# A change to a kernel

A Trainium2 kernel in raw Bass. Each change is traced through the code before it is run; then its result is given, and at the end why.

## The inputs

From the reference program:

~~~python
kernel_name = 'mk_metaformer_d4_conv_nhwc768_r4_90e6b5'
~~~

The reference program's inputs, by name, type and shape:

~~~text
x: float32 [1, 16, 16, 192]
L0_conv_wq: float32 [12, 16, 192]
L0_conv_bq: float32 [12, 16]
L0_conv_wk: float32 [12, 16, 192]
L0_conv_bk: float32 [12, 16]
L0_conv_wv: float32 [12, 16, 192]
L0_conv_bv: float32 [12, 16]
L0_conv_rel_pos_h: float32 [31, 16]
L0_conv_rel_pos_w: float32 [31, 16]
L0_conv_proj_w: float32 [192, 192]
L0_conv_proj_b: float32 [192]
L0_ffn_Wg: float32 [192, 8]
L0_ffn_W1: float32 [8, 192, 768]
L0_ffn_b1: float32 [8, 768]
L0_ffn_W2: float32 [8, 768, 192]
L0_ffn_b2: float32 [8, 192]
L1_conv_qkv_w: float32 [192, 576]
L1_conv_qkv_b: float32 [576]
L1_conv_proj_w: float32 [192, 192]
L1_conv_proj_b: float32 [192]
L1_conv_rel_pos_h: float32 [63, 16]
L1_conv_rel_pos_w: float32 [63, 16]
L1_ffn_Wr: float32 [192, 8]
L1_ffn_br: float32 [8]
L1_ffn_Wfc: float32 [8, 192, 768]
L1_ffn_bfc: float32 [8, 768]
L1_ffn_Wproj: float32 [8, 768, 192]
L1_ffn_bproj: float32 [8, 192]
L2_conv_qkv_w: float32 [192, 576]
L2_conv_qkv_b: float32 [576]
L2_conv_proj_w: float32 [192, 192]
L2_conv_proj_b: float32 [192]
L2_conv_rel_pos_h: float32 [63, 16]
L2_conv_rel_pos_w: float32 [63, 16]
L2_ffn_ln1_w: float32 [192]
L2_ffn_ln2_w: float32 [192]
L2_ffn_c_attn_w: float32 [576, 192]
L2_ffn_c_proj_w: float32 [192, 192]
L2_ffn_w_g: float32 [8, 192]
L2_ffn_c_fc: float32 [8, 192, 768]
L2_ffn_c_proj_e: float32 [8, 768, 192]
L3_conv_gate_w: float32 [8, 192]
L3_conv_w1: float32 [8, 768, 192]
L3_conv_b1: float32 [8, 768]
L3_conv_w2: float32 [8, 192, 768]
L3_conv_b2: float32 [8, 192]
L3_conv_ws1: float32 [768, 192]
L3_conv_bs1: float32 [768]
L3_conv_ws2: float32 [192, 768]
L3_conv_bs2: float32 [192]
L3_ffn_Wg_s: float32 [1, 192, 384]
L3_ffn_Wu_s: float32 [1, 192, 384]
L3_ffn_Wd_s: float32 [1, 384, 192]
L3_ffn_Wg_r: float32 [8, 192, 384]
L3_ffn_Wu_r: float32 [8, 192, 384]
L3_ffn_Wd_r: float32 [8, 384, 192]
L3_ffn_W_router: float32 [192, 8]
L3_ffn_expert_bias: float32 [8]
~~~

## The kernel

This version passes the check below. Parts that the changes do not touch are left out, as marked.

~~~python
from contextlib import ExitStack
import concourse.bass as bass
from concourse import mybir
F32 = mybir.dt.float32
F32R = mybir.dt.float32r
U32 = mybir.dt.uint32
ALU = mybir.AluOpType
ACT = mybir.ActivationFunctionType
AX = mybir.AxisListType
P = 128
SIDE = 16
T = SIDE * SIDE
TT = T // P
# ... lines 14 to 19 stand in the diff
PAIRS = NH // 2
GROUPS = NH // 4
REL = 2 * SIDE - 1
RELS = 2 * REL
RELW = RELS * NH
RELH = RELW // KC
E = 8
HB = 3
CAP = 64
NEG = -3.0e38
CONST = {}
# ... lines 31 to 36 left out
ATTN = (dict(rel=True, eps=1e-6), dict(rel=True, eps=1e-6), dict(rel=True, eps=1e-6), dict(rel=False, eps=1e-5))
MOE = (
    dict(n=8, act="relu", b=True, rbias=False, over_all=True, cap=False, eps=1e-5),
    dict(n=8, act="gelu_tanh", b=True, rbias=True, over_all=False, cap=False, eps=1e-5),
    dict(n=8, act="gelu", b=False, rbias=False, over_all=False, cap=True, eps=1e-5),
    dict(n=9, act="gelu", b=True, rbias=False, over_all=False, cap=False, eps=1e-6),
    dict(n=9, act="glu", b=False, rbias=True, over_all=False, cap=False, eps=1e-5),
)
BASE = [sum(m["n"] for m in MOE[:i] if not m["cap"]) for i in range(len(MOE) + 1)]
EP = E // 2
SHIFT = (0, 0, 0, 0, 1)
CAP_SLOT = (0, 1, 2, 3, 4, 5, 0, 1)
# ... lines 49 to 54 stand in the diff
        def sb(name, shape, dt=F32):
            return ctx.enter_context(nc.sbuf_tensor(name, shape, dt))
        def sem(name):
            return ctx.enter_context(nc.semaphore(name))
        x = sb("x", [P, TT, C])
        tln = sb("tln", [P, TT, C])
        xb = sb("xb", [P, TT, C])
        stats = sb("stats", [P, TT, 6])
        moments = sb("moments", [P, TT, 2])
# ... lines 64 to 71 stand in the diff
        wproj = sb("wproj", [P, 4, GROUPS, C])
        bqkv = sb("bqkv", [P, 3, 3 * C])
        bproj = sb("bproj", [P, 3, C])
        bq4 = sb("bq4", [P, 3, C])
        bq_col = sb("bq_col", [CH, 3, KC])
        reltab = sb("reltab", [CH, 3, RELH])
        qTs = sb("qTs", [CH, KC, T])
# ... lines 79 to 86 left out
        nmax = sb("nmax", [P, 2, TT, 2])
        rsum = sb("rsum", [P, 2, TT, 2])
        rinv = sb("rinv", [P, 2, TT, 2])
# ... lines 90 to 107 stand in the diff
        top8 = sb("top8", [P, TT, 8])
        top_i = sb("top_i", [P, TT, 8], U32)
        top_f = sb("top_f", [P, TT, 2])
# ... lines 111 to 119 left out
        gT = sb("gT", [E + 1, T])
# ... lines 121 to 123 left out
        xdT = pT[0:CH, 1].rearrange("p t h k -> p t (h k)")
        hplace = smask[:, 0].rearrange("p t h k -> p (t h k)")[:, 0:768]
        hplaceT = hid[:, 0:HB, :].rearrange("p c t -> p (c t)")
        yplace = smask[:, 1].rearrange("p t h k -> p (t h k)")[:, 0:C]
        scratch = nc.dram_tensor("rel_scratch", [3, T, RELW], F32, kind="Internal").ap()
        bank = [ctx.enter_context(nc.psum_tensor(f"bank{i}", [P, 512], F32)) for i in range(8)]
# ... lines 130 to 136 stand in the diff
        mw_in = [sem(f"moe_small_in{i}") for i in range(5)]
        slot_in = [sem(f"expert_weights_in{s}") for s in range(6)]
        rel_out = [sem(f"rel_to_dram{t}") for t in range(TT)]
        rel_in = [sem(f"rel_from_dram{t}") for t in range(TT)]
        y_out = sem("result_out")
        dve_own, pool_own = sem("dve_own"), sem("pool_own")
# ... lines 143 to 149 stand in the diff
        q_rel_ready = sem("q_rel_ready")
        v_psum, v_ready = sem("v_psum"), sem("v_ready")
        kT_psum, kT_dve, kT_act = sem("kT_psum"), sem("kT_dve"), sem("kT_act")
        qT_psum, qT_dve, qT_act = sem("qT_psum"), sem("qT_dve"), sem("qT_act")
        s_psum, nmax_ready, exp_ready = sem("scores_psum"), sem("nmax_ready"), sem("exp_ready")
        rinv_ready, p_ready = sem("rinv_ready"), sem("probs_ready")
        pT_psum, pT_dve, pT_act = sem("pT_psum"), sem("pT_dve"), sem("pT_act")
        o_psum, o_ready = sem("o_psum"), sem("o_ready")
        proj_psum = sem("proj_psum")
        r_psum, negm_ready, expl_ready = sem("router_psum"), sem("neg_logit_max_ready"), sem("exp_logits_ready")
        sel_ready, pos_psum, gates_ready = sem("selection_ready"), sem("positions_psum"), sem("gates_ready")
        gT_psum, gT_ready, b2_psum = sem("gatesT_psum"), sem("gatesT_ready"), sem("b2_psum")
        h_psum, h_ready = sem("hidden_psum"), sem("hidden_ready")
        silu_ready, glu_ready = sem("silu_ready"), sem("glu_ready")
        xT_hi_ready, xT_lo_ready = sem("xT_high_ready"), sem("xT_low_ready")
        w1_hi_ready, w1_lo_ready = sem("w1_high_ready"), sem("w1_low_ready")
        disp_ready, comb_ready = sem("dispatch_ready"), sem("combine_ready")
        xd_psum, xd_act, xd_dve = sem("dispatched_psum"), sem("dispatched_act"), sem("dispatched_dve")
        combT_psum, combT_act, combT_dve = sem("combT_psum"), sem("combT_act"), sem("combT_dve")
        hp_psum, hp_ready = sem("pair_hidden_psum"), sem("pair_hidden_ready")
        hpT_psum, hpT_act, hpT_dve = sem("pair_hiddenT_psum"), sem("pair_hiddenT_act"), sem("pair_hiddenT_dve")
        yp_psum, yp_ready, sum_psum = sem("pair_out_psum"), sem("pair_out_ready"), sem("sum_psum")
        y_psum, acc_done = sem("expert_out_psum"), sem("expert_out_added")
# ... lines 173 to 178 stand in the diff
            step_h, step_w = SIDE * RELW, RELW
            if along == 0:
                first_at, step_h = t * (SIDE // TT) * NH, step_h + NH
            else:
                first_at, step_w = REL * NH, step_w + NH
            return bass.AP(scratch.tensor, i * T * RELW + t * P * RELW + first_at,
# ... lines 185 to 192 left out
        def _(sp):
            def load_expert(m, j, i):
# ... lines 195 to 197 left out
                if m == 2:
                    s = CAP_SLOT[e]
                    if e < 2:
                        sp.wait_ge(y_psum, 2 * (BASE[m] + i - 1))
                    elif e in (4, 5):
                        sp.wait_ge(v_psum, 3)
                    elif e >= 6:
                        sp.wait_ge(yp_psum, 1)
                elif m == 3 and first:
                    sp.wait_ge(yp_psum, EP)
# ... lines 208 to 214 stand in the diff
            def load_attn(i):
                sp.dma_start(wqkv[:, i], a[f"A{i}_wqkv"]).then_inc(aw_in[i], 16)
                sp.dma_start(wproj[:, i], a[f"A{i}_wproj"]).then_inc(aw_in[i], 16)
                if ATTN[i]["rel"]:
                    sp.dma_start(bq_col[:, i], a[f"A{i}_bq"]).then_inc(aw_in[i], 16)
                    sp.dma_start(reltab[:, i], a[f"A{i}_reltab"]).then_inc(aw_in[i], 16)
# ... lines 221 to 227 stand in the diff
                if MOE[m]["b"]:
                    n = MOE[m]["n"]
                    k = (0, 1, None, 2)[m]
                    sp.dma_start(b1[:, k, 0:n * 2 * HB], a[f"M{m}_b1"]).then_inc(mw_in[m], 16)
                    sp.dma_start(b2[0:n, k], a[f"M{m}_b2"]).then_inc(mw_in[m], 16)
            sp.dma_start(x[:, :, :], a["x"].rearrange("(t p) c -> p t c", p=P)).then_inc(x_in, 16)
# ... lines 234 to 240 stand in the diff
                        if n == 2:
                            load_expert(2, 1, 0)
                            load_expert(2, 1, 1)
# ... lines 244 to 248 left out
                        else:
# ... lines 250 to 252 left out
                            sp.dma_start(lnw[:, :, :], a["lnw"]).then_inc(mw_in[2], 16)
                    if ATTN[n]["rel"]:
                        for t in range(TT):
                            sp.wait_ge(rel_dve, TT * n + t + 1)
                            sp.wait_ge(rel_act, TT * n + t + 1)
                            sp.dma_start(scratch[n, t * P:(t + 1) * P, :], relall[:, t].rearrange("p r n -> p (r n)"))\
                                .then_inc(rel_out[t], 16)
                        for t in range(TT):
                            sp.wait_ge(rel_out[t], 16 * (n + 1))
                            if n == 0 and t == 0:
                                sp.wait_ge(rel_out[1], 16)
# ... lines 264 to 285 left out
            sp.wait_ge(acc_done, 2 * BASE[-1])
            sp.dma_start(out.rearrange("(t p) c -> p t c", p=P), x[:, :, :]).then_inc(y_out, 16)
            sp.wait_ge(y_out, 16)
        @block.gpsimd
        def _(pool):
            own = [0]
            def then(ins):
                own[0] += 1
                ins.then_inc(pool_own, 1)
            def ln(n):
                pool.wait_ge(var_ready, n + 1)
                pool.tensor_tensor(rstd[:, :], var_eps[:, :], minus_half[:, :], ALU.pow).then_inc(rstd_ready, 1)
# ... lines 298 to 307 left out
            for t in range(TT):
                at = CONST["onehot"].start + t * 2 * SIDE
                oh = consts[:, at:at + SIDE].unsqueeze(1).broadcast_to([P, NH, SIDE])
                pool.tensor_copy(k_st[:, t, :, HD:HD + SIDE], oh).then_inc(kst_ready, 1)
                at = CONST["rowhot"].start + t * SIDE
                oh = consts[:, at:at + SIDE].unsqueeze(1).broadcast_to([P, NH, SIDE])
                pool.tensor_copy(q_st[:, t, :, HD + SIDE:HD + 2 * SIDE], oh).then_inc(kst_ready, 1)
            def attn(n):
                if n == 1:
                    pool.wait_ge(kT_psum, 3)
                    for t in range(TT):
                        at = CONST["onehot"].start + t * 2 * SIDE + SIDE
# ... lines 320 to 339 left out
            nln = 1
            for kind, n in BLOCKS:
# ... lines 342 to 349 left out
                else:
                    ln(nln)
                    nln += 1
                    if n == 2:
                        pool.wait_ge(gates_ready, n + 1)
                        for t in range(TT):
                            pool.wait_ge(disp_ready, t + 1)
                            pool.tensor_tensor(comb[:, t].rearrange("p (e c) -> p e c", e=E),
                                               disp[:, t].rearrange("p (e c) -> p e c", e=E),
                                               gates[:, t, 0:E].unsqueeze(2).broadcast_to([P, E, CAP]), ALU.mult)\
                                .then_inc(comb_ready, 1)
# ... lines 361 to 373 stand in the diff
                        act.wait_ge(rel_psum, 4 * n + 2 * t + 2)
                        act.activation(relall[:, t, :, NH // 2:NH],
                                       bank[B_REL[2 * t + 1]][:, 0:RELH].rearrange("p (r n) -> p r n", n=NH // 2),
                                       ACT.Copy).then_inc(rel_act, 1)
                if n == 0:
                    act.wait_ge(pool_ready, 4)
                for b in range(3):
                    act.wait_ge(kT_psum, 3 * n + b + 1)
                    act.activation(kT[0:SLOT, 2 * b:2 * b + 2, 0, :],
                                   bank[B_KT[b]][0:SLOT, :].rearrange("p (a t) -> p a t", a=2), ACT.Copy).then_inc(kT_act, 1)
                for b in (0, 2):
                    act.wait_ge(qT_psum, 3 * n + b + 1)
                    act.activation(qT[:, 2 * b:2 * b + 2, :].rearrange("p a t -> p (a t)"), bank[B_QT[b]][:, :], ACT.Copy).then_inc(qT_act, 1)
                def exps(p):
                    for t in range(TT):
                        act.wait_ge(nmax_ready, 2 * (n * PAIRS + p) + t + 1)
                        for h in range(2):
                            src = smask[:, p % 2, t, h] if n == 3 else bank[B_S[p % 2][t]][:, h * T:(h + 1) * T]
# ... lines 392 to 395 left out
                for p in range(PAIRS):
                    act.wait_ge(pT_psum, n * PAIRS + p + 1)
                    act.activation(pT[:, p % 2, 0].rearrange("p h t -> p (h t)"), bank[B_PT[0]][:, :], ACT.Copy).then_inc(pT_act, 1)
                    if p + 2 < PAIRS:
                        exps(p + 2)
                    if p % 2:
                        g = p // 2
                        act.wait_ge(o_psum, n * PAIRS + p + 1)
                        act.activation(oT[:, g, :], bank[B_O[g]][:, 0:T], ACT.Copy).then_inc(o_ready, 1)
            def split(m, j, i):
                s = (i + SHIFT[m]) % 2
                act.wait_ge(slot_in[s], 32 * (j + USED[m][s] + 1))
                for b in range(HB):
                    act.activation(w1_cols(w1_hi, b), w1_cols(w1[s], b), ACT.Copy).then_inc(w1_hi_ready, 1)
            def places():
                act.wait_ge(xd_psum, 1)
                act.activation(xdT[:, 0], bank[B_XD[0]][0:CH, :], ACT.Copy, scale=lnw[:, 1, 0:1]).then_inc(xd_act, 1)
# ... lines 413 to 421 left out
                act.activation(combT[:, 2:4, :].rearrange("p a t -> p (a t)"), bank[B_HT[1]][:, :], ACT.Copy).then_inc(combT_act, 1)
                for ep in range(EP):
                    act.wait_ge(hpT_psum, 2 * ep + 1)
                    act.activation(hplaceT[:, 0:384], bank[B_HT[0]][:, 0:384], ACT.Copy).then_inc(hpT_act, 1)
                    if ep + 1 < EP:
# ... lines 427 to 435 stand in the diff
                if cfg["b"]:
# ... lines 437 to 443 stand in the diff
                        if cfg["act"] == "glu":
                            act.activation(silu_g[:, b, :], bank[B_H[b]][:, 0:T], ACT.Silu).then_inc(silu_ready, 1)
                        elif not cfg["b"]:
                            act.activation(hid[:, 2 * b:2 * b + 2, :].rearrange("p c t -> p (c t)"), bank[B_H[b]][:, :],
                                           FUNC[cfg["act"]]).then_inc(h_ready, 1)
                        else:
                            kb = (0, 1, None, 2)[m]
                            for c in range(2):
                                at = (2 * j + i) * 2 * HB + 2 * b + c
                                ins = act.activation(hid[:, 2 * b + c, :], bank[B_H[b]][:, c * T:(c + 1) * T],
                                                     FUNC[cfg["act"]], bias=b1[:, kb, bass.ds(at, 1)])
# ... lines 455 to 466 stand in the diff
                if cfg["n"] > E:
                    expert(E // 2, 0)
            k = 0
# ... lines 470 to 476 stand in the diff
                    moe(n, k)
                k += 1
        @block.tensor
        def _(pe):
# ... lines 481 to 504 stand in the diff
                    pe.wait_ge(qTs_ready, 2 * (n + 1))
                    for t in range(TT):
                        for h in range(KC):
                            pe.matmul(bank[B_REL[2 * t + h]][:, 0:RELH], qTs[:, h, t * P:(t + 1) * P], reltab[:, n],
# ... lines 509 to 515 stand in the diff
                    pe.wait_ge(kst_ready, 2 * TT)
                    pe.wait_ge(q_rel_ready, 4)
                elif n == 1:
# ... lines 519 to 583 left out
            def places():
# ... lines 585 to 596 left out
                def up(ep):
                    for ab in range(2):
                        s = CAP_SLOT[2 * ep + ab]
                        pe.wait_ge(slot_in[s], 32 * ((USED[2][s] if s < 2 else 0) + (ep == 3) + 1))
                    for b in range(2):
                        for c in range(KC):
                            for ab in range(2):
# ... lines 604 to 610 stand in the diff
                    pe.wait_ge(yp_ready, ep + 1)
                    if ep == 0:
                        pe.wait_ge(combT_act, 1)
# ... lines 614 to 631 left out
                for ep in range(EP):
# ... lines 633 to 646 left out
                    for c in range(2 * HB):
# ... lines 648 to 651 left out
                        for ab in range(2):
                            ins = pe.matmul(bank[B_YP][ab * CAP:(ab + 1) * CAP, 0:C],
                                            hplaceT[:, c * P + ab * CAP:c * P + (ab + 1) * CAP],
                                            w2[CAP_SLOT[2 * ep + ab]][:, c * C:(c + 1) * C],
                                            start=(c == 0), stop=(c == 2 * HB - 1))
                    ins.then_inc(yp_psum, 1)
                add(EP - 1)
# ... lines 659 to 685 stand in the diff
                    for c in range(nc2):
                        if glu:
                            pe.wait_ge(glu_ready, 3 * (2 * j + g - BASE[4]) + c + 1)
                        elif c % 2 == 0:
                            pe.wait_ge(h_ready, 3 * (2 * j + g) + c // 2 + 1)
                        for t in range(TT):
                            ins = pe.matmul(bank[B_Y[t]][:, 0:C], hid[:, c, t * P:(t + 1) * P], w2[s][:, c * C:(c + 1) * C],
                                            start=(c == 0), stop=(c == nc2 - 1))
# ... lines 694 to 699 stand in the diff
                    if cfg["b"]:
                        kb = (0, 1, None, 2)[m]
                        n = cfg["n"]
                        if i == 0:
                            pe.wait_ge(gates_ready, m + 1)
                            for t in range(TT):
                                ins = pe.transpose(bank[B_R][0:n, T + t * P:T + (t + 1) * P], gates[:, t, 0:n], ident)
                            ins.then_inc(gT_psum, 1)
                        else:
                            pe.wait_ge(gT_ready, kb + 1)
# ... lines 710 to 712 left out
                            ins.then_inc(b2_psum, 1)
# ... lines 714 to 718 left out
            nln = 0
            for k, (kind, n) in enumerate(BLOCKS):
                if (kind, n) == ("attn", 3):
                    nln += 1
                x_transposed(k, nln)
                nln += 1
                (attn if kind == "attn" else moe)(n, k)
        @block.vector
        def _(dve):
            own = [0]
            def then(ins):
                own[0] += 1
# ... lines 731 to 737 stand in the diff
                for t in range(TT):
                    then(dve.bn_aggr(moments[:, t, :], stats[:, t, :]))
                settle()
# ... lines 741 to 748 stand in the diff
                heads = "p (h d) -> p h d"
                if ATTN[n]["rel"]:
                    dve.wait_ge(aw_in[n], 96)
                    then(dve.tensor_scalar(bq4[:, n, :], bqkv[:, n, 0:C], scale, None, ALU.mult))
                    dve.wait_ge(qTs_psum, n + 1)
                    for h in range(KC):
                        dve.tensor_scalar(qTs[:, h, :], bank[B_QT0][0:CH, h * T:(h + 1) * T], bq_col[:, n, h:h + 1], None, ALU.add)\
# ... lines 756 to 778 left out
                for t in range(TT):
                    vp = bank[B_V][:, t * C:(t + 1) * C].rearrange(heads, h=NH)
                    if ATTN[n]["rel"]:
                        ins = dve.tensor_tensor(v_st[:, t, :, 0:HD], vp, bqkv[:, n, 2 * C:3 * C].rearrange(heads, h=NH), ALU.add)
# ... lines 783 to 794 left out
                def row_max(p):
                    for t in range(TT):
                        dve.wait_ge(s_psum, 2 * (n * PAIRS + p) + t + 1)
                        s = bank[B_S[p % 2][t]][:, :].rearrange("p (h k) -> p h k", h=2)
                        if n == 3:
                            at = CONST["causal"].start + t * T
# ... lines 801 to 822 left out
                dst = (tln if n == 3 else x)[:, :, :].rearrange("p t c -> p (t c)")
                then(dve.tensor_tensor(dst, bank[B_PROJ][:, 0:TT * C], res, ALU.add))
                settle()
            def split(m, j, i):
                s = (i + SHIFT[m]) % 2
                for b in range(HB):
                    dve.wait_ge(w1_hi_ready, 3 * (2 * j + BASE[m] + i) + b + 1)
                    dve.tensor_tensor(w1_cols(w1_lo, b), w1_cols(w1[s], b), w1_cols(w1_hi, b).bitcast(F32), ALU.subtract)\
                        .then_inc(w1_lo_ready, 1)
# ... lines 832 to 840 stand in the diff
                    dve.wait_ge(mw_in[m], {1: 80, 4: 48}[m])
                    then(dve.tensor_tensor(logits[:, :, :], lp, rbias[:, m // 4], ALU.add))
                else:
                    then(dve.tensor_copy(logits[:, :, :], lp))
                settle()
                for t in range(TT):
                    then(dve.max(top8[:, t, :], logits[:, t, :]))
                settle()
                dve.tensor_scalar(nmax_l[:, :], top8[:, :, 0], -1.0, None, ALU.mult).then_inc(negm_ready, 1)
# ... lines 850 to 857 left out
                for t in range(TT):
                    ins = dve.scalar_tensor_tensor(sel[:, t, :], iota, top_f[:, t, 1:2], first[:, t, :], ALU.is_equal, ALU.add)
# ... lines 860 to 895 left out
                def add(j, i):
                    g = BASE[m] + i
                    for t in range(TT):
                        dve.wait_ge(y_psum, 2 * (2 * j + g) + t + 1)
                        dve.scalar_tensor_tensor(x[:, t, :], bank[B_Y[t]][:, 0:C], gates[:, t, bass.ds(2 * j + i, 1)],
                                                 x[:, t, :], ALU.mult, ALU.add).then_inc(acc_done, 1)
                if cfg["cap"]:
                    then(dve.tensor_tensor(x[:, :, :], x[:, :, :], tln[:, :, :], ALU.add))
                    dve.wait_ge(xd_psum, 1)
                    dve.tensor_scalar(xdT[:, 1], bank[B_XD[1]][0:CH, :], lnw[:, 1, 1:2], None, ALU.mult).then_inc(xd_dve, 1)
# ... lines 906 to 913 left out
                    settle()
                    then(dve.tensor_tensor(x[:, :, :], bank[B_SUM][:, 0:TT * C].rearrange("p (t c) -> p t c", t=TT), x[:, :, :], ALU.add))
                    settle()
                    return
                glu(0, 0)
# ... lines 919 to 930 stand in the diff
                        add(j - 1 + i, 1 - i)
# ... lines 932 to 937 stand in the diff
                else:
                    add(E // 2 - 1, 1)
# ... lines 940 to 946 stand in the diff
                    dve.wait_ge(xn_ready, 2 * nln)
                    ln(nln, tln, 1e-5)
# ... lines 949 to 958 stand in the diff
    def rows(w):
        return np.ascontiguousarray(w.reshape(KC, CH, -1).transpose(1, 0, 2))
    def heads_padded(w):
        p = np.zeros((GROUPS, 4, 32, w.shape[1]), w.dtype)
        p[:, :, :HD] = w.reshape(GROUPS, 4, HD, -1)
        return np.ascontiguousarray(p.reshape(GROUPS, P, -1).transpose(1, 0, 2))
    def rel_table(th, tw, n):
        t = np.zeros((NH // KC, HD, RELS, NH // KC), th.dtype)
        tw = tw[:REL]
        both = np.concatenate([th[:REL], tw if n else tw[::-1]], 0).T
# ... lines 969 to 974 stand in the diff
        n = w.shape[0]
        return np.ascontiguousarray(w.reshape(n, -1, P, C).transpose(0, 2, 1, 3).reshape(n, P, -1))
    def cols(b):
        return np.ascontiguousarray(b.reshape(b.shape[0], -1, P).transpose(2, 0, 1).reshape(P, -1))
    a = {"x": i["x"].reshape(T, C)}
    qkv = [np.concatenate([i[f"L0_conv_w{n}"].reshape(C, C).T for n in "qkv"], 1), i["L1_conv_qkv_w"],
# ... lines 981 to 991 left out
    w1 = [i["L0_ffn_W1"], i["L1_ffn_Wfc"], i["L2_ffn_c_fc"],
          np.concatenate([i["L3_conv_w1"], i["L3_conv_ws1"][None]], 0).transpose(0, 2, 1)]
    w2 = [i["L0_ffn_W2"], i["L1_ffn_Wproj"], i["L2_ffn_c_proj_e"],
          np.concatenate([i["L3_conv_w2"], i["L3_conv_ws2"][None]], 0).transpose(0, 2, 1)]
    gu = [np.concatenate([i[f"L3_ffn_{n}_r"], i[f"L3_ffn_{n}_s"]], 0).reshape(E + 1, C, HB, 1, P) for n in ("Wg", "Wu")]
    w1.append(np.concatenate(gu, 3).reshape(E + 1, C, 2 * HB * P))
# ... lines 998 to 1004 stand in the diff
    a["M3_b1"] = cols(np.concatenate([i["L3_conv_b1"], i["L3_conv_bs1"][None]], 0))
    a["M3_b2"] = np.concatenate([i["L3_conv_b2"], i["L3_conv_bs2"][None]], 0)
    a["lnw"] = np.ascontiguousarray(np.stack([i["L2_ffn_ln1_w"], i["L2_ffn_ln2_w"]], 0).reshape(2, KC, CH).transpose(2, 0, 1))
    c = np.zeros((P, CONST_W), np.float32)
    c[:, CONST["ident"]] = np.eye(P)
    c[:, CONST["earlier"]] = np.triu(np.ones((P, P)), 1)
# ... lines 1011 to 1013 left out
    tok = np.arange(T)
# ... lines 1015 to 1039 left out
~~~

## The check

Each version is built for the chip and then run in the instruction-level simulator with its race detector on. The run must end, and the outputs must be finite and agree with the reference within bounds. A version can fail by a data race, a semaphore race, a deadlock, NaN or inf, wrong values, a read of memory that it has not written, or a refusal by the build. The simulator fills memory that was never written with NaN and refuses most reads of bytes that still belong to an earlier tile. The race detector takes semaphore waits and drains, with what follows from them, as order. Queue order serves between TensorE's matmuls and transposes, except in the row-tile case below; on another engine it does not order a compute instruction's write after an earlier compute instruction's read, whatever the distance. It also counts as data races, when nothing orders them, two engines on one PSUM bank and 32-partition quadrant, reads included; two matmuls from different row tiles of one tiling mode into one bank and quadrant; and two Pool instructions in which different Q7 cores both read or both write the same 16 partitions, the cores being counted from each operand's start partition. A wait on an engine's compute instruction covers its earlier compute instructions. Most reads of SBUF or PSUM bytes last written under another tensor's name are refused, padding included.

## Change 1, to the kernel above

~~~diff
--- before.py
+++ after.py
@@ -14,6 +14,7 @@
 C = 192
 KC = 2
 CH = C // KC
+CR = C - P
 NH = 12
 HD = C // NH
 SLOT = 64
@@ -49,6 +50,7 @@
 USED = ((0, 0), (4, 4), (8, 8), (10, 10), (15, 14))
 FUNC = {"relu": ACT.Relu, "gelu_tanh": ACT.Gelu_apprx_tanh, "gelu": ACT.Gelu, "glu": ACT.Silu}
 BLOCKS = (("attn", 0), ("moe", 0), ("attn", 1), ("moe", 1), ("attn", 2), ("attn", 3), ("moe", 2), ("moe", 3), ("moe", 4))
+LN_WEIGHT = {("attn", 3): 0, ("moe", 2): 1}
 def metaformer_kernel(nc, a, out):
     ctx = ExitStack()
     with ctx:
@@ -64,8 +66,8 @@
         var_eps = sb("var_eps", [P, TT])
         minus_half = sb("minus_half", [P, TT])
         rstd = sb("rstd", [P, TT])
-        xn = sb("xn", [P, TT, C])
-        xT = sb("xT", [CH, KC, T])
+        xn = sb("xn", [P, TT, C + CR])
+        xT = sb("xT", [P, KC, T])
         consts = sb("consts", [P, CONST_W])
         ident = consts[:, CONST["ident"]]
         wqkv = sb("wqkv", [CH, 4, KC, 3 * C])
@@ -90,18 +92,18 @@
         probs = sb("probs", [P, 2, TT, 2, T])
         pT = sb("pT", [P, 2, TT, 2, T])
         oT = sb("oT", [P, GROUPS, T])
-        w1 = [sb(f"w1_{s}", [CH, KC * 768]) for s in range(4)]
+        w1 = [sb(f"w1_{s}", [P, KC * 768]) for s in range(4)]
         w2 = [sb(f"w2_{s}", [P, 2 * HB * C]) for s in range(4)]
         w1 += [wqkv[:, :, :, :].rearrange("p i c n -> p (i c n)")[:, k * KC * 768:(k + 1) * KC * 768] for k in range(2)]
         w2 += [wproj[:, :, :, :].rearrange("p i g n -> p (i g n)")[:, 0:2 * HB * C],
                bqkv[:, :, :].rearrange("p i n -> p (i n)")[:, 0:2 * HB * C]]
-        wr = sb("wr", [CH, 5, KC, E])
+        wr = sb("wr", [P, 5, KC, E])
         rbias = sb("rbias", [P, 2, TT, E])
         b1 = sb("b1", [P, 3, 9 * 2 * HB])
         b2 = sb("b2", [9, 3, C])
         lnw = sb("lnw", [CH, 2, KC])
-        w1_hi, w1_lo = sb("w1_hi", [CH, KC, 768], F32R), sb("w1_lo", [CH, KC, 768], F32R)
-        xT_hi, xT_lo = sb("xT_hi", [CH, KC, T], F32R), sb("xT_lo", [CH, KC, T], F32R)
+        w1_hi, w1_lo = sb("w1_hi", [P, KC, 768], F32R), sb("w1_lo", [P, KC, 768], F32R)
+        xT_hi, xT_lo = sb("xT_hi", [P, KC, T], F32R), sb("xT_lo", [P, T], F32R)
         hid = sb("hid", [P, 2 * HB, T])
         silu_g = sb("silu_g", [P, HB, T])
         logits = sb("logits", [P, TT, E])
@@ -130,7 +132,8 @@
         B_QT0, B_QK, B_REL, B_V = 0, (1, 2), (3, 4, 5, 6), 7
         B_KT, B_QT = (0, 1, 2), (3, 4, 5)
         B_S, B_PT, B_O, B_PROJ = ((6, 7), (0, 1)), (2, 3), (4, 5, 4), 2
-        B_H, B_Y, B_R, B_B2, B_LN = (0, 1, 2), (3, 4), 5, 6, 7
+        B_H, B_Y, B_R, B_B2 = (0, 1, 2), (3, 4), 5, 6
+        B_LN = (7, 6)
         B_XD, B_HP, B_HT, B_YP, B_SUM = (0, 1), ((0, 1), (2, 3)), (5, 6), 7, 4
         x_in, c_in = sem("x_in"), sem("consts_in")
         aw_in = [sem(f"attn_weights_in{i}") for i in range(4)]
@@ -143,7 +146,7 @@
         pool_ready = sem("pool_constants_ready")
         kst_ready = sem("k_onehots_ready")
         var_ready, rstd_ready, xn_ready = sem("var_ready"), sem("rstd_ready"), sem("xn_ready")
-        xT_psum, xT_ready = sem("xT_psum"), sem("xT_ready")
+        xT_psum, xT_act, xT_dve = sem("xT_psum"), sem("xT_act"), sem("xT_dve")
         qTs_psum, qTs_ready = sem("qTs_psum"), sem("qTs_ready")
         qk_psum, qk_ready = sem("qk_psum"), sem("qk_ready")
         rel_psum, rel_dve, rel_act = sem("rel_psum"), sem("rel_copied_dve"), sem("rel_copied_act")
@@ -173,6 +176,8 @@
         def w1_cols(w, b):
             w = w[:, :] if len(w.shape) == 2 else w[:, :, :].rearrange("p k n -> p (k n)")
             return w.rearrange("p (k n) -> p k n", k=KC)[:, :, b * 2 * P:(b + 1) * 2 * P]
+        def ln_bank(t, rows):
+            return bank[B_LN[t]][0:rows, 0:KC * P].rearrange("p (k n) -> p k n", k=KC)
         def split_count(m):
             return m + 1 if m < 2 else m
         def rel_ap(i, t, along):
@@ -208,7 +213,7 @@
                 elif m or not first:
                     sp.wait_ge(y_psum, 2 * (2 * j + BASE[m] + i - 1))
                 n2 = a[f"M{m}_w2"].shape[2]
-                sp.dma_start(w1[s][:, :], a[f"M{m}_w1"][bass.ds(e, 1)].rearrange("a p n -> (a p) n"))\
+                sp.dma_start(w1[s][0:a[f"M{m}_w1"].shape[1], :], a[f"M{m}_w1"][bass.ds(e, 1)].rearrange("a p n -> (a p) n"))\
                     .then_inc(slot_in[s], 16)
                 sp.dma_start(w2[s][:, 0:n2], a[f"M{m}_w2"][bass.ds(e, 1)].rearrange("a p n -> (a p) n"))\
                     .then_inc(slot_in[s], 16)
@@ -221,7 +226,7 @@
                     sp.dma_start(bqkv[:, i], a[f"A{i}_bqkv"].partition_broadcast(P)).then_inc(aw_in[i], 16)
                     sp.dma_start(bproj[:, i], a[f"A{i}_bproj"].partition_broadcast(P)).then_inc(aw_in[i], 16)
             def load_small(m):
-                sp.dma_start(wr[:, m], a[f"M{m}_wr"]).then_inc(mw_in[m], 16)
+                sp.dma_start(wr[0:a[f"M{m}_wr"].shape[0], m], a[f"M{m}_wr"]).then_inc(mw_in[m], 16)
                 if MOE[m]["rbias"]:
                     for t in range(TT):
                         sp.dma_start(rbias[:, m // 4, t], a[f"M{m}_rbias"].partition_broadcast(P)).then_inc(mw_in[m], 16)
@@ -234,7 +239,6 @@
             sp.dma_start(consts[:, :], a["consts"]).then_inc(c_in, 16)
             load_attn(0)
             load_small(0)
-            nrel = 0
             for kind, n in BLOCKS:
                 if kind == "attn":
                     if n < 3:
@@ -361,13 +365,21 @@
         @block.scalar
         def _(act):
             def x_transposed(k, weight):
-                act.wait_ge(xT_psum, k + 1)
+                kind, n = BLOCKS[k]
+                split_too = kind == "moe" and not MOE[n]["cap"]
+                rows = P if split_too else CH
+                for t in range(TT if split_too else 0):
+                    act.wait_ge(xT_psum, TT * k + t + 1)
+                    act.activation(xT_hi[:, :, t * P:(t + 1) * P], ln_bank(t, P), ACT.Copy).then_inc(xT_hi_ready, 1)
+                act.wait_ge(xT_psum, TT * k + 1)
+                if split_too:
+                    act.wait_ge(xT_lo_ready, TT * (split_count(n) - 1) + 1)
+                for c in range(KC if weight is not None else 0):
+                    act.wait_ge(mw_in[2], 32)
+                    ins = act.activation(xT[0:CH, c, 0:P], ln_bank(0, CH)[:, c], ACT.Copy, scale=lnw[:, weight, c:c + 1])
                 if weight is None:
-                    act.activation(xT[:, :, :].rearrange("p k t -> p (k t)"), bank[B_LN][0:CH, :], ACT.Copy).then_inc(xT_ready, 1)
-                else:
-                    act.wait_ge(mw_in[2], 32)
-                    act.activation(xT[:, 0], bank[B_LN][0:CH, 0:T], ACT.Copy, scale=lnw[:, weight, 0:1])
-                    act.activation(xT[:, 1], bank[B_LN][0:CH, T:2 * T], ACT.Copy, scale=lnw[:, weight, 1:2]).then_inc(xT_ready, 1)
+                    ins = act.activation(xT[0:rows, :, 0:P], ln_bank(0, rows), ACT.Copy)
+                ins.then_inc(xT_act, 1)
             def attn(n):
                 if ATTN[n]["rel"]:
                     for t in range(TT):
@@ -427,9 +439,6 @@
                         gelu(ep + 1)
             def moe(m, k):
                 cfg = MOE[m]
-                if not cfg["cap"]:
-                    act.wait_ge(xT_ready, k + 1)
-                    act.activation(xT_hi[:, :, :], xT[:, :, :], ACT.Copy).then_inc(xT_hi_ready, 1)
                 act.wait_ge(negm_ready, m + 1)
                 for t in range(TT):
                     act.activation(expl[:, t, :], logits[:, t, :], ACT.Exp, bias=nmax_l[:, t:t + 1]).then_inc(expl_ready, 1)
@@ -437,7 +446,7 @@
                     act.wait_ge(mw_in[m], {0: 48, 1: 80, 3: 48}[m])
                 def expert(j, i):
                     g = BASE[m] + i
-                    if not (isinstance(j, int) and j + i == 0):
+                    if not (isinstance(j, int) and j == 0):
                         split(m, j, i)
                     for b in range(HB):
                         act.wait_ge(h_psum, 3 * (2 * j + g) + b + 1)
@@ -455,12 +464,13 @@
                             ins.then_inc(h_ready, 1)
                 if cfg["cap"]:
                     return places()
-                for i in range(2):
-                    expert(0, i)
-                    if cfg["b"] and i == 0:
-                        kb = (0, 1, None, 2)[m]
-                        act.wait_ge(gT_psum, kb + 1)
-                        act.activation(gT[0:cfg["n"], :], bank[B_R][0:cfg["n"], T:2 * T], ACT.Copy).then_inc(gT_ready, 1)
+                expert(0, 0)
+                split(m, 0, 1)
+                if cfg["b"]:
+                    kb = (0, 1, None, 2)[m]
+                    act.wait_ge(gT_psum, kb + 1)
+                    act.activation(gT[0:cfg["n"], :], bank[B_R][0:cfg["n"], T:2 * T], ACT.Copy).then_inc(gT_ready, 1)
+                expert(0, 1)
                 with act.Fori(1, E // 2) as j:
                     for i in range(2):
                         expert(j, i)
@@ -470,7 +480,7 @@
             for kind, n in BLOCKS:
                 if kind == "moe" and n != 2:
                     split(n, 0, 0)
-                x_transposed(k, {("attn", 3): 0, ("moe", 2): 1}.get((kind, n)))
+                x_transposed(k, LN_WEIGHT.get((kind, n)))
                 if kind == "attn":
                     attn(n)
                 else:
@@ -481,24 +491,25 @@
             def x_transposed(k, n):
                 if k == 0:
                     pe.wait_ge(c_in, 16)
+                wide = P if BLOCKS[k][0] == "moe" and BLOCKS[k][1] != 2 else CH
                 for t in range(TT):
                     pe.wait_ge(xn_ready, 2 * n + t + 1)
                     for c in range(KC):
-                        ins = pe.transpose(bank[B_LN][0:CH, c * T + t * P:c * T + (t + 1) * P],
-                                           xn[:, t, c * CH:(c + 1) * CH], ident)
-                ins.then_inc(xT_psum, 1)
+                        ins = pe.transpose(bank[B_LN[t]][0:wide, c * P:(c + 1) * P], xn[:, t, c * wide:(c + 1) * wide], ident)
+                    ins.then_inc(xT_psum, 1)
             def attn(n, k):
                 pe.wait_ge(aw_in[n], 96 if ATTN[n]["rel"] else 32)
-                pe.wait_ge(xT_ready, k + 1)
+                pe.wait_ge(xT_act, k + 1)
+                pe.wait_ge(xT_dve, k + 1)
                 if ATTN[n]["rel"]:
                     for h in range(KC):
                         for c in range(KC):
                             ins = pe.matmul(bank[B_QT0][0:CH, h * T:(h + 1) * T], wqkv[:, n, c, h * CH:(h + 1) * CH],
-                                            xT[:, c, :], start=(c == 0), stop=(c == KC - 1))
+                                            xT[0:CH, c, :], start=(c == 0), stop=(c == KC - 1))
                     ins.then_inc(qTs_psum, 1)
                 for t in range(TT):
                     for c in range(KC):
-                        ins = pe.matmul(bank[B_QK[t]][:, 0:2 * C], xT[:, c, t * P:(t + 1) * P], wqkv[:, n, c, 0:2 * C],
+                        ins = pe.matmul(bank[B_QK[t]][:, 0:2 * C], xT[0:CH, c, t * P:(t + 1) * P], wqkv[:, n, c, 0:2 * C],
                                         start=(c == 0), stop=(c == KC - 1))
                     ins.then_inc(qk_psum, 1)
                 if ATTN[n]["rel"]:
@@ -509,7 +520,7 @@
                                       start=True, stop=True).then_inc(rel_psum, 1)
                 for t in range(TT):
                     for c in range(KC):
-                        ins = pe.matmul(bank[B_V][:, t * C:(t + 1) * C], xT[:, c, t * P:(t + 1) * P],
+                        ins = pe.matmul(bank[B_V][:, t * C:(t + 1) * C], xT[0:CH, c, t * P:(t + 1) * P],
                                         wqkv[:, n, c, 2 * C:3 * C], start=(c == 0), stop=(c == KC - 1))
                 ins.then_inc(v_psum, 1)
                 if n == 0:
@@ -604,7 +615,7 @@
                                 e = 2 * ep + ab
                                 ins = pe.matmul(bank[B_HP[ep % 2][b]][ab * CAP:(ab + 1) * CAP, 0:384],
                                                 xdT[:, c, e * CAP:(e + 1) * CAP],
-                                                w1[CAP_SLOT[e]][:, c * 768 + b * 384:c * 768 + (b + 1) * 384],
+                                                w1[CAP_SLOT[e]][0:CH, c * 768 + b * 384:c * 768 + (b + 1) * 384],
                                                 start=(c == 0), stop=(c == KC - 1))
                         ins.then_inc(hp_psum, 1)
                 def add(ep):
@@ -659,27 +670,35 @@
             def moe(m, k):
                 cfg = MOE[m]
                 pe.wait_ge(mw_in[m], {0: 48, 1: 80, 2: 32, 3: 48, 4: 48}[m])
-                pe.wait_ge(xT_ready, k + 1)
-                for t in range(TT):
-                    for c in range(KC):
-                        ins = pe.matmul(bank[B_R][:, t * E:(t + 1) * E], xT[:, c, t * P:(t + 1) * P], wr[:, m, c, :],
-                                        start=(c == 0), stop=(c == KC - 1))
-                ins.then_inc(r_psum, 1)
+                def router():
+                    pe.wait_ge(xT_act, k + 1)
+                    pe.wait_ge(xT_dve, k + 1)
+                    for t in range(TT):
+                        for c in range(KC):
+                            rows = CH if cfg["cap"] else (P, CR)[c]
+                            ins = pe.matmul(bank[B_R][:, t * E:(t + 1) * E], xT[0:rows, c, t * P:(t + 1) * P],
+                                            wr[0:rows, m, c, :], start=(c == 0), stop=(c == KC - 1))
+                    ins.then_inc(r_psum, 1)
                 def expert(j, i):
                     g = BASE[m] + i
                     s = (i + SHIFT[m]) % 2
                     glu = cfg["act"] == "glu"
                     pe.wait_ge(slot_in[s], 32 * (j + USED[m][s] + 1))
-                    if isinstance(j, int) and j == 0 and i == 0:
-                        pe.wait_ge(xT_lo_ready, split_count(m))
+                    very_first = isinstance(j, int) and j == 0 and i == 0
+                    if very_first:
+                        pe.wait_ge(xT_lo_ready, TT * split_count(m))
                     for b in range(HB):
+                        if very_first and b == 1:
+                            router()
                         pe.wait_ge(w1_lo_ready, 3 * (2 * j + g) + b + 1)
                         for c2 in range(2):
                             at = (2 * b + c2) * P
-                            for c in range(KC):
-                                for k, (w, xs) in enumerate(((w1_hi, xT_hi), (w1_hi, xT_lo), (w1_lo, xT_hi))):
-                                    ins = pe.matmul(bank[B_H[b]][:, c2 * T:(c2 + 1) * T], w[:, c, at:at + P], xs[:, c, :],
-                                                    start=(c == 0 and k == 0), stop=(c == KC - 1 and k == 2))
+                            for q, (w, xs) in enumerate(((w1_hi[:, 0, at:at + P], xT_hi[:, 0, :]),
+                                                         (w1_hi[:, 0, at:at + P], xT_lo[:, :]),
+                                                         (w1_hi[:, 1, at:at + P], xT_hi[:, 1, :]),
+                                                         (w1_lo[:, 0, at:at + P], xT_hi[:, 0, :]),
+                                                         (w1_lo[0:CR, 1, at:at + P], xT_hi[0:CR, 1, :]))):
+                                ins = pe.matmul(bank[B_H[b]][:, c2 * T:(c2 + 1) * T], w, xs, start=(q == 0), stop=(q == 4))
                         ins.then_inc(h_psum, 1)
                     pe.wait_ge(acc_done, 2 * (2 * j + g))
                     nc2 = HB if glu else 2 * HB
@@ -694,6 +713,7 @@
                             if c == nc2 - 1:
                                 ins.then_inc(y_psum, 1)
                 if cfg["cap"]:
+                    router()
                     return places()
                 for i in range(2):
                     expert(0, i)
@@ -731,7 +751,7 @@
                 ins.then_inc(dve_own, 1)
             def settle():
                 dve.wait_ge(dve_own, own[0])
-            def ln(n, src, eps, dst=xn):
+            def ln(n, src, eps, dst=xn, twice=False):
                 for t in range(TT):
                     then(dve.bn_stats(stats[:, t, :], src[:, t, :]))
                 settle()
@@ -741,8 +761,29 @@
                 dve.tensor_scalar(var_eps[:, :], moments[:, :, 1], eps, None, ALU.add).then_inc(var_ready, 1)
                 dve.wait_ge(rstd_ready, n + 1)
                 for t in range(TT):
-                    dve.tensor_scalar(dst[:, t, :], src[:, t, :], moments[:, t, 0:1], rstd[:, t:t + 1],
-                                      ALU.subtract, ALU.mult).then_inc(xn_ready, 1)
+                    ins = dve.tensor_scalar(dst[:, t, 0:C], src[:, t, :], moments[:, t, 0:1], rstd[:, t:t + 1],
+                                            ALU.subtract, ALU.mult)
+                    if twice:
+                        ins = dve.tensor_scalar(dst[:, t, C:], src[:, t, P:], moments[:, t, 0:1], rstd[:, t:t + 1],
+                                                ALU.subtract, ALU.mult)
+                    ins.then_inc(xn_ready, 1)
+            def x_transposed(k, weight):
+                kind, n = BLOCKS[k]
+                split_too = kind == "moe" and not MOE[n]["cap"]
+                rows = P if split_too else CH
+                for t in range(TT if split_too else 0):
+                    dve.wait_ge(xT_hi_ready, TT * (split_count(n) - 1) + t + 1)
+                    tok = slice(t * P, (t + 1) * P)
+                    dve.tensor_tensor(xT_lo[:, tok], ln_bank(t, P)[:, 0], xT_hi[:, 0, tok].bitcast(F32), ALU.subtract)
+                    dve.tensor_tensor(xT_hi[CR:P, 1, tok], ln_bank(t, P)[CR:P, 1], xT_hi[CR:P, 1, tok].bitcast(F32), ALU.subtract)\
+                        .then_inc(xT_lo_ready, 1)
+                dve.wait_ge(xT_psum, TT * (k + 1))
+                for c in range(KC if weight is not None else 0):
+                    dve.wait_ge(mw_in[2], 32)
+                    ins = dve.tensor_scalar(xT[0:CH, c, P:T], ln_bank(1, CH)[:, c], lnw[:, weight, c:c + 1], None, ALU.mult)
+                if weight is None:
+                    ins = dve.tensor_copy(xT[0:rows, :, P:T], ln_bank(1, rows))
+                ins.then_inc(xT_dve, 1)
             def attn(n):
                 src = tln if n == 3 else x
                 scale = float(HD) ** -0.5
@@ -832,9 +873,6 @@
             def moe(m):
                 cfg = MOE[m]
                 iota = consts[:, CONST["iota"]]
-                if not cfg["cap"]:
-                    dve.wait_ge(xT_hi_ready, split_count(m))
-                    dve.tensor_tensor(xT_lo[:, :, :], xT[:, :, :], xT_hi[:, :, :].bitcast(F32), ALU.subtract).then_inc(xT_lo_ready, 1)
                 dve.wait_ge(r_psum, m + 1)
                 lp = bank[B_R][:, 0:TT * E].rearrange("p (t e) -> p t e", t=TT)
                 if cfg["rbias"]:
@@ -919,12 +957,6 @@
                 split(m, 0, 1)
                 add(0, 0)
                 glu(0, 1)
-                if cfg["b"]:
-                    k = (0, 1, None, 2)[m]
-                    dve.wait_ge(b2_psum, k + 1)
-                    dve.wait_ge(acc_done, 2 * (BASE[m] + 1))
-                    then(dve.tensor_tensor(x[:, :, :], bank[B_B2][:, 0:TT * C].rearrange("p (t c) -> p t c", t=TT), x[:, :, :], ALU.add))
-                    settle()
                 with dve.Fori(1, E // 2) as j:
                     for i in range(2):
                         split(m, j, i)
@@ -932,6 +964,13 @@
                         glu(j, i)
                 if cfg["n"] > E:
                     split(m, E // 2, 0)
+                if cfg["b"]:
+                    k = (0, 1, None, 2)[m]
+                    dve.wait_ge(b2_psum, k + 1)
+                    dve.wait_ge(acc_done, 2 * (BASE[m] + E - 1))
+                    then(dve.tensor_tensor(x[:, :, :], bank[B_B2][:, 0:TT * C].rearrange("p (t c) -> p t c", t=TT), x[:, :, :], ALU.add))
+                    settle()
+                if cfg["n"] > E:
                     add(E // 2 - 1, 1)
                     glu(E // 2, 0)
                     add(E // 2, 0)
@@ -940,7 +979,7 @@
                 dve.wait_ge(acc_done, 2 * BASE[m + 1])
             dve.wait_ge(x_in, 16)
             nln = 0
-            for kind, n in BLOCKS:
+            for k, (kind, n) in enumerate(BLOCKS):
                 if (kind, n) == ("attn", 3):
                     ln(nln, x, 1e-5, tln)
                     nln += 1
@@ -949,10 +988,11 @@
                 elif (kind, n) == ("moe", 2):
                     ln(nln, tln, 1e-5)
                 else:
-                    ln(nln, x, (ATTN if kind == "attn" else MOE)[n]["eps"])
+                    ln(nln, x, (ATTN if kind == "attn" else MOE)[n]["eps"], twice=kind == "moe")
                 nln += 1
                 if kind == "moe" and n != 2:
                     split(n, 0, 0)
+                x_transposed(k, LN_WEIGHT.get((kind, n)))
                 (attn if kind == "attn" else moe)(n)
 def _layout(i):
     import numpy as np
@@ -969,6 +1009,10 @@
         for h in range(NH // KC):
             t[h, :, :, h] = both
         return np.ascontiguousarray(t.reshape(CH, RELH))
+    def rows_twice(w):
+        return np.ascontiguousarray(np.stack([w[:P], np.concatenate([w[P:], w[P:]], 0)], 1))
+    def up_twice(w):
+        return np.stack([rows_twice(v).reshape(P, -1) for v in w], 0)
     def up(w):
         return np.ascontiguousarray(w.reshape(w.shape[0], KC, CH, -1).transpose(0, 2, 1, 3).reshape(w.shape[0], CH, -1))
     def down(w):
@@ -998,7 +1042,8 @@
     w2.append(np.concatenate([i["L3_ffn_Wd_r"], i["L3_ffn_Wd_s"]], 0))
     wr = [i["L0_ffn_Wg"], i["L1_ffn_Wr"], i["L2_ffn_w_g"].T, i["L3_conv_gate_w"].T, i["L3_ffn_W_router"]]
     for m in range(5):
-        a[f"M{m}_w1"], a[f"M{m}_w2"], a[f"M{m}_wr"] = up(w1[m]), down(w2[m]), rows(wr[m])
+        a[f"M{m}_w1"], a[f"M{m}_wr"] = (up(w1[m]), rows(wr[m])) if MOE[m]["cap"] else (up_twice(w1[m]), rows_twice(wr[m]))
+        a[f"M{m}_w2"] = down(w2[m])
     a["M1_rbias"], a["M4_rbias"] = i["L1_ffn_br"], i["L3_ffn_expert_bias"]
     a["M0_b1"], a["M0_b2"] = cols(i["L0_ffn_b1"]), i["L0_ffn_b2"]
     a["M1_b1"], a["M1_b2"] = cols(i["L1_ffn_bfc"]), i["L1_ffn_bproj"]
~~~

### Trace

1. Hunks in order.
- CR = 64, LN_WEIGHT, ln_bank.
- xn becomes 256 wide; xT, w1, wr, w1_hi, w1_lo and xT_hi take 128 partitions; xT_lo becomes [128, 256].
- B_LN becomes banks 7 and 6, one per token tile.
- xT_ready is replaced by xT_act and xT_dve.
- The w1 and wr DMAs take the source's partition count; nrel goes.
- ACT x_transposed makes xT_hi and half of xT. ACT moe loses the hi copy, and split(m, 0, 1) moves before the gT copy.
- PE transposes 128 or 96 wide, the router moves inside the first expert, and five up matmuls replace six.
- DVE ln writes 64 columns twice, gains x_transposed, and adds b2 after the loop.
- Host layout: rows_twice, up_twice.

2. Widths and first writes. For a non-cap moe, `twice=kind == "moe"` writes xn columns 0:192, then `dst[:, t, C:]` (64 columns) from `src[:, t, P:]` (64 columns). The transposes read columns 0:128 and 128:256, all written. moe 2 uses the branch without twice and wide = 96, so it reads only 0:192. `dst=tln` also takes 0:C only. `xn_ready` sits on the second instruction, which covers the first.

3. Space. Partition counts do not change bytes per partition; xn gains 512 and xT_lo loses 1024. Semaphores gain one.

4. Do the five matmuls give the same product? Chunk 0 (K=128) has hi·hi, hi·lo and lo·hi. Chunk 1 has rows 0:64 and 64:128 both holding channels 128:192. `w1_hi[:, 1]` times `xT_hi[:, 1, :]` gives hi·hi on rows 0:64. On rows 64:128 DVE has overwritten xT_hi with bank minus hi, giving hi·lo. `w1_lo[0:CR, 1]` with `xT_hi[0:CR, 1]` is lo·hi. start falls on q=0 and stop on q=4. The host's rows_twice stacks `w[:P]` and `w[P:]` twice into [128, 2, n], so the weight rows match. The router's rows (128, 64) match too; cap keeps 96 and the old layouts. The product is complete.

5. Operand legality. `xT_hi[CR:P, 1, tok]` starts at partition 64 with 64 rows, as does its PSUM input. Each DVE instruction has one PSUM tensor and one SBUF tensor, within the Trainium skill's PSUM page (at most one PSUM tensor input). The K=64 matmuls sit on rows 0:64 only; no second row tile of a 64-row mode writes that bank, and the K=128 ones are the full array. PSUM outputs stay at 256 columns per half bank.

6. Do the engines meet in bank 7 or 6 in a non-cap moe? Take k=1, m=0. PE raises xT_psum to 3 (bank 7), then 4 (bank 6). ACT copies hi t=0 at 3 and hi t=1 at 4. DVE starts on bank 7 at xT_hi_ready 1, so ACT has left bank 7; it starts on bank 6 at xT_hi_ready 2, so ACT has left bank 6. ACT's xT copy from bank 7 waits `xT_lo_ready` TT*0+1 = 1, which follows both DVE reads of bank 7. DVE's xT copy is in bank 6, where ACT does nothing more. For m=4 split_count is 4: thresholds 7 and 8 for hi, 7 for ACT's lo wait, 8 for PE. m=2 increments neither, so counts hold for m=3 (5, 6). In attn and moe 2, ACT touches only bank 7 at TT*k+1 and DVE only bank 6 at TT*(k+1).

7. Is bank 6 free when the next block transposes into it? b2's reader is DVE, followed by settle and later by ln's xn_ready. Attention's scores there are read before probabilities, projection and DVE's x result. Combine data in bank 6 feeds the sum that DVE adds into x. In the same block, PE writes b2 into bank 6 only after router()'s `pe.wait_ge(xT_dve, k + 1)`, and attn writes B_REL and B_V after both waits. No overlap remains.

8. Write after read on SBUF. ACT writes xT_hi after xT_psum, a PE increment behind all earlier PE matmuls. The PSUM page states that matmuls complete in program order. DVE's xT_lo and xT_hi writes follow through xT_hi_ready. DVE's xT write waits xT_psum TT*(k+1), and its next ln overwrites xn after that same wait. ACT t=1 and DVE t=0 touch disjoint token columns of xT_hi.

9. Removed waits. PE no longer waits before b=0, but it waits xT_lo_ready TT*split_count(m), behind all ACT hi copies and DVE writes, and w1_lo_ready. Banks 0 to 2 had their old readers finish before this block's xn_ready. The router waits both xT semaphores.

10. Could split(m, 0, 1), now before gT, overwrite w1_hi under PE? ACT's expert(0, 0) has waited h_psum for b=0, 1, 2, so PE has finished expert 0's up matmuls. expert(0, 1) skips its own split since j == 0; expert(4, 0) still splits. The w1_hi_ready order is unchanged.

11. Is there a cycle? ACT: split, hi, lo wait, xT, negm, expl, expert 0, split 1, gT. DVE: ln, split, lo, xT, gating, glu 0, split 1, add 0. PE: transposes, b=0, router, b=1 and 2, then y. The negm that ACT needs comes from the router, which itself waits only xT_act and xT_dve and stands behind b=0 on PE; w1_lo for expert 0 is already made by DVE before gating. b=0's h waiting in bank 0 holds nobody up. gT_psum needs gates_ready and expert 0's y, both independent of split 1. The order runs through.

12. b2 add. Adds issued before it: add(0,0), then (0,1), (1,0), (1,1), (2,0), (2,1), (3,0), seven experts. `acc_done >= 2 * (BASE[m] + E - 1)` is 14 above the base, exactly met. settle precedes add(3, 1). add(0, 1), which lost the preceding settle, waits y_psum, and PE issued that y after `acc_done` 2*(BASE+1). Sums are merely reordered.

13. DMA: `w1[s][0:96]` for cap fits the 96-partition wqkv views; non-cap uses slots 0 and 1, with 128 rows filled. Reuse of a slot after a non-cap expert still waits y_psum, after both splits. Uses of xT_ready, B_LN or nrel in left-out lines cannot be seen; the verdict does not lean on them.

14. No fault was found. The riskiest new access is ACT and DVE both returning to bank 7; it is closed by `act.wait_ge(xT_lo_ready, TT * (split_count(n) - 1) + 1)`. The forecast is that the version passes.

Verdict before the run: it passes the check (chance of passing: 86 in 100).

### Result

The version passed the check.

## Why change 1 passed

A near version failed with a data race:

~~~text
PsumBankConflict: PSUM bank conflict (core 0): DVE READ(bank7) and the earlier Activation READ(bank7) both use PSUM bank 7, partitions 0-31, and nothing orders them: the earlier instruction is Activation instruction #46 and engine DVE is only synchronized with Activation instructions through #45.
Prior Instruction I-571 : ACT Activation out=[dt.float32@xT_set:[[512, 128], [1, 512]]] in=[dt.float32@bank7_set:[[512, 128], [1, 512]], 0, 1, 0] func=ActivationFunctionType.Copy  update:S[xT_ready]++1
[cut]
~~~

From that version to this one (the hunks that bear on the fault; 7 others are left out):

~~~diff
--- before.py
+++ after.py
@@ -132,5 +133,6 @@
         B_KT, B_QT = (0, 1, 2), (3, 4, 5)
         B_S, B_PT, B_O, B_PROJ = ((6, 7), (0, 1)), (2, 3), (4, 5, 4), 2
-        B_H, B_Y, B_R, B_B2, B_LN = (0, 1, 2), (3, 4), 5, 6, 7
+        B_H, B_Y, B_R, B_B2 = (0, 1, 2), (3, 4), 5, 6
+        B_LN = (7, 6)
         B_XD, B_HP, B_HT, B_YP, B_SUM = (0, 1), ((0, 1), (2, 3)), (5, 6), 7, 4
         x_in, c_in = sem("x_in"), sem("consts_in")
@@ -175,4 +177,6 @@
             w = w[:, :] if len(w.shape) == 2 else w[:, :, :].rearrange("p k n -> p (k n)")
             return w.rearrange("p (k n) -> p k n", k=KC)[:, :, b * 2 * P:(b + 1) * 2 * P]
+        def ln_bank(t, rows):
+            return bank[B_LN[t]][0:rows, 0:KC * P].rearrange("p (k n) -> p k n", k=KC)
         def split_count(m):
             return m + 1 if m < 2 else m
@@ -362,15 +366,19 @@
         def _(act):
             def x_transposed(k, weight):
-                act.wait_ge(xT_psum, k + 1)
-                if weight is not None:
+                kind, n = BLOCKS[k]
+                split_too = kind == "moe" and not MOE[n]["cap"]
+                rows = P if split_too else CH
+                for t in range(TT if split_too else 0):
+                    act.wait_ge(xT_psum, TT * k + t + 1)
+                    act.activation(xT_hi[:, :, t * P:(t + 1) * P], ln_bank(t, P), ACT.Copy).then_inc(xT_hi_ready, 1)
+                act.wait_ge(xT_psum, TT * k + 1)
+                if split_too:
+                    act.wait_ge(xT_lo_ready, TT * (split_count(n) - 1) + 1)
+                for c in range(KC if weight is not None else 0):
                     act.wait_ge(mw_in[2], 32)
-                    act.activation(xT[0:CH, 0], bank[B_LN][0:CH, 0:T], ACT.Copy, scale=lnw[:, weight, 0:1])
-                    act.activation(xT[0:CH, 1], bank[B_LN][0:CH, T:2 * T], ACT.Copy, scale=lnw[:, weight, 1:2]).then_inc(xT_ready, 1)
-                    return
-                rows = CH
-                if BLOCKS[k][0] == "moe":
-                    rows = P
-                    act.activation(xT_hi[:, :, :].rearrange("p k t -> p (k t)"), bank[B_LN][:, :], ACT.Copy).then_inc(xT_hi_ready, 1)
-                act.activation(xT[0:rows, :, :].rearrange("p k t -> p (k t)"), bank[B_LN][0:rows, :], ACT.Copy).then_inc(xT_ready, 1)
+                    ins = act.activation(xT[0:CH, c, 0:P], ln_bank(0, CH)[:, c], ACT.Copy, scale=lnw[:, weight, c:c + 1])
+                if weight is None:
+                    ins = act.activation(xT[0:rows, :, 0:P], ln_bank(0, rows), ACT.Copy)
+                ins.then_inc(xT_act, 1)
             def attn(n):
                 if ATTN[n]["rel"]:
@@ -488,10 +496,10 @@
                     pe.wait_ge(xn_ready, 2 * n + t + 1)
                     for c in range(KC):
-                        ins = pe.transpose(bank[B_LN][0:wide, c * T + t * P:c * T + (t + 1) * P],
-                                           xn[:, t, c * wide:(c + 1) * wide], ident)
-                ins.then_inc(xT_psum, 1)
+                        ins = pe.transpose(bank[B_LN[t]][0:wide, c * P:(c + 1) * P], xn[:, t, c * wide:(c + 1) * wide], ident)
+                    ins.then_inc(xT_psum, 1)
             def attn(n, k):
                 pe.wait_ge(aw_in[n], 96 if ATTN[n]["rel"] else 32)
-                pe.wait_ge(xT_ready, k + 1)
+                pe.wait_ge(xT_act, k + 1)
+                pe.wait_ge(xT_dve, k + 1)
                 if ATTN[n]["rel"]:
                     for h in range(KC):
@@ -754,4 +768,21 @@
                                                 ALU.subtract, ALU.mult)
                     ins.then_inc(xn_ready, 1)
+            def x_transposed(k, weight):
+                kind, n = BLOCKS[k]
+                split_too = kind == "moe" and not MOE[n]["cap"]
+                rows = P if split_too else CH
+                for t in range(TT if split_too else 0):
+                    dve.wait_ge(xT_hi_ready, TT * (split_count(n) - 1) + t + 1)
+                    tok = slice(t * P, (t + 1) * P)
+                    dve.tensor_tensor(xT_lo[:, tok], ln_bank(t, P)[:, 0], xT_hi[:, 0, tok].bitcast(F32), ALU.subtract)
+                    dve.tensor_tensor(xT_hi[CR:P, 1, tok], ln_bank(t, P)[CR:P, 1], xT_hi[CR:P, 1, tok].bitcast(F32), ALU.subtract)\
+                        .then_inc(xT_lo_ready, 1)
+                dve.wait_ge(xT_psum, TT * (k + 1))
+                for c in range(KC if weight is not None else 0):
+                    dve.wait_ge(mw_in[2], 32)
+                    ins = dve.tensor_scalar(xT[0:CH, c, P:T], ln_bank(1, CH)[:, c], lnw[:, weight, c:c + 1], None, ALU.mult)
+                if weight is None:
+                    ins = dve.tensor_copy(xT[0:rows, :, P:T], ln_bank(1, rows))
+                ins.then_inc(xT_dve, 1)
             def attn(n):
                 src = tln if n == 3 else x
@@ -843,9 +874,4 @@
                 cfg = MOE[m]
                 iota = consts[:, CONST["iota"]]
-                if not cfg["cap"]:
-                    dve.wait_ge(xT_hi_ready, split_count(m))
-                    dve.tensor_tensor(xT_lo[:, :], bank[B_LN][:, 0:T], xT_hi[:, 0].bitcast(F32), ALU.subtract)
-                    dve.tensor_tensor(xT_hi[CR:P, 1], bank[B_LN][CR:P, T:2 * T], xT_hi[CR:P, 1].bitcast(F32), ALU.subtract)\
-                        .then_inc(xT_lo_ready, 1)
                 dve.wait_ge(r_psum, m + 1)
                 lp = bank[B_R][:, 0:TT * E].rearrange("p (t e) -> p t e", t=TT)
@@ -967,4 +993,5 @@
                 if kind == "moe" and n != 2:
                     split(n, 0, 0)
+                x_transposed(k, LN_WEIGHT.get((kind, n)))
                 (attn if kind == "attn" else moe)(n)
 def _layout(i):
~~~

The change could most easily have broken in bank 7 in a non-cap MoE block, where ACT reads the transposed tile twice (for `xT_hi`, then for `xT`) and DVE reads it in between for the low part. The checker's rule, also in the Trainium skill's PSUM page, counts two engines on one bank and quadrant, reads included.

The near version's DVE waited only `dve.wait_ge(xT_hi_ready, split_count(m))`. ACT's next instruction copied the same `bank[B_LN]` into `xT`, incrementing `xT_ready`. The message shows that copy as Activation #46, with DVE synchronized only through #45, likely the `xT_hi` copy. The DVE instruction is not printed; it is likely one of the two removed `tensor_tensor` subtractions.

In this version ACT re-reads bank 7 only after `act.wait_ge(xT_lo_ready, TT * (split_count(n) - 1) + 1)`. For m=0 that is 1, raised by DVE's second t=0 subtraction. Meanwhile `B_LN = (7, 6)` puts ACT's t=1 high copy in bank 6. DVE enters bank 6 at `xT_hi_ready` 2, after that copy, and makes its own `xT` half there, where ACT's `x_transposed` does not return.

On a chip. No chip run of this version is shown, and a pass in the simulator leaves that open.

The trace in hindsight. The forecast was right. Step 6 decided it: 3 and 4 for `xT_psum`, 1 and 2 for `xT_hi_ready`, and 1 for ACT's low wait recount correctly for m=0, as do 7, 8, 7 and 8 for m=4. Step 14 is false in "ACT and DVE both returning to bank 7": only ACT returns; DVE's `x_transposed` reads it in the t=0 pass alone and then copies from bank 6. The seven adds and 14 of step 12 hold. Step 7 (the combine data and b2 in bank 6) and step 13 rested partly on left-out lines. The pass settles both for the checker.

To carry over. When one PSUM bank's data is read by two engines in turn, check that an engine coming back for a second read waits for the other engine's read, not only that the other waited for its first.
